# A change to a kernel

A Trainium2 kernel in raw Bass. Each change is traced through the code before it is run; then its result is given, and at the end why.

## The inputs

From the reference program:

~~~python
kernel_name = 'mk_xattn_ffn_d1_seqx_r8_71bc03'
~~~

The reference program's inputs, by name, type and shape:

~~~text
x: float32 [16, 128, 128]
ctx_1024: float32 [16, 128, 128]
L0_xattn_Wq: float32 [8, 64]
L0_xattn_bq: float32 [64]
L0_xattn_Wk: float32 [8, 64]
L0_xattn_bk: float32 [64]
L0_xattn_Wv: float32 [8, 64]
L0_xattn_bv: float32 [64]
L0_xattn_Wo: float32 [1024, 128]
L0_xattn_bo: float32 [128]
L0_ffn_router_w: float32 [128, 8]
L0_ffn_wv: float32 [8, 128, 512]
L0_ffn_sv: float32 [8, 1, 512]
L0_ffn_w: float32 [8, 128, 512]
L0_ffn_s: float32 [8, 1, 512]
L0_ffn_w1: float32 [8, 512, 128]
L0_ffn_s1: float32 [8, 1, 128]
~~~

## The kernel

This version passes the check below. Parts that the changes do not touch are left out, as marked.

~~~python
from contextlib import ExitStack
import concourse.bass as bass
from concourse import mybir
ALU = mybir.AluOpType
ACT = mybir.ActivationFunctionType
AX_X = mybir.AxisListType.X
F32 = mybir.dt.float32
I32 = mybir.dt.int32
U32 = mybir.dt.uint32
P = 128
NT = 16
G = 4
NG = NT // G
H = 16
HD = 8
DK = 64
E = 8
F = 512
FC = F // P
TOP = 2
ROWW = P + 2
TOKENS = NT * P
REGION = TOKENS + P
TILES = (TOP * TOKENS + E * (P - 1)) // P
SPARE = TOP * G
assert SPARE >= TILES - TOP * TOKENS // P
EARLY_G = NG // 2
EARLY = -(-(TOP * TOKENS * EARLY_G // NG - E * (P - 1)) // P)
MID_G = NG - 1
MID = -(-(TOP * TOKENS * MID_G // NG - E * (P - 1)) // P)
MIDDLE = MID - EARLY
LEFT = TILES - MID
assert REGION % P == 0
ROWS = E * REGION + SPARE * P
NOWHERE = 1 << 20
XB = 12
EPS = 1e-5
SCALE = DK ** -0.5
def xattn_moe_kernel(nc, x, ctx, Wq, bq, Wk, bk, Wv, bv, Wo, bo, router_w, wv, sv, w, s, w1, s1, out):
    stack = ExitStack()
    with stack:
        def sb(name, shape, dt=F32):
            return stack.enter_context(nc.sbuf_tensor(name, shape, dt))
        def sem(name):
            return stack.enter_context(nc.semaphore(name))
        bank = [stack.enter_context(nc.psum_tensor(f"bank{i}", [P, 512], F32)) for i in range(8)]
        halves = {"at": 256}
        def in_bank7(*shape):
            many = 1
            for n in shape:
                many *= n
            at = slice(halves["at"], halves["at"] + many)
            halves["at"] += many
            assert halves["at"] <= 512
            if len(shape) == 1:
                return bank[7][:, at]
            return bank[7][:, at].rearrange("p (a b) -> p a b", a=shape[0])
        expert_col, best = in_bank7(G, E), in_bank7(G)
        r_sum, r_inv, place = in_bank7(G), in_bank7(G), in_bank7(TOP, G)
        routed = nc.dram_tensor("routed", [ROWS, ROWW], F32, kind="Internal").ap()
        expert_out = nc.dram_tensor("expert_out", [TOP * TOKENS, P], F32, kind="Internal").ap()
        ident = sb("ident", [P, P])
        ones = sb("ones", [P, P])
        before = sb("before", [P, P])
        head_mask = sb("head_mask", [P, H])
        minus_half = sb("minus_half", [P, NT])
        eps = sb("eps", [P, NT])
        pause_dve, pause_act = sb("pause_dve", [P, 2]), sb("pause_act", [P, 1])
        expert_no = sb("expert_no", [P, G, E])
        keep = sb("keep", [P, E, G + 1])
        tile_edges = sb("tile_edges", [P, E, NT])
        tile_no = sb("tile_no", [P, TILES, E])
# ... lines 73 to 95 left out
        mv = sb("mv", [P, NT, 2])
        rstd = sb("rstd", [P, NT])
        shift = sb("shift", [P, NT])
        vtmp = sb("vtmp", [P, NT])
        xn = sb("xn", [P, 2, P])
        xnT = sb("xnT", [P, G, P])
        qk = sb("qk", [P, 2, HD, H * H])
        neg_max = sb("neg_max", [P, 2, H])
        scoresT = sb("scoresT", [P, 2, P])
        shifted = sb("shifted", [P, 2, H, H])
        probs = sb("probs", [P, 2, H, H])
        rowsum = sb("rowsum", [P, 2, H])
        rowinv = sb("rowinv", [P, 2, H])
        pv = sb("pv", [P, 2, H, H, HD])
        zT = sb("zT", [P, 2, P])
        mv2 = sb("mv2", [P, NT, 2])
        vtmp2 = sb("vtmp2", [P, G])
        centre2 = sb("centre2", [P, G])
        root_p = sb("root_p", [P, G])
        sum2 = sb("sum2", [P, NT])
        squares = sb("squares", [P, 2, P])
        rstd2 = sb("rstd2", [P, G])
        shift2 = sb("shift2", [P, G])
        rows_of = [sb(f"rows{b}", [P, G, TOP, ROWW]) for b in range(3)]
        dest = sb("dest", [P, NT, TOP])
# ... lines 121 to 168 left out
        ld_ctx = [sem(f"ld_ctx{g}") for g in range(NG)]
        ld_wv, ld_wg, ld_gs, ld_w1, ld_s1 = (sem(n) for n in ("ld_wv", "ld_wg", "ld_gs", "ld_w1", "ld_s1"))
        pool_set = sem("pool_set")
        setup_pe, setup_dve, setup_step = sem("setup_pe"), sem("setup_dve"), sem("setup_step")
        ln1_mv, ln1_rstd, ln1_shift = sem("ln1_mv"), sem("ln1_rstd"), sem("ln1_shift")
        ln1_eps, ln1_centre = sem("ln1_eps"), sem("ln1_centre")
        ln1_stats = sem("ln1_stats")
        ctx_turned = sem("ctx_turned")
        xn_ready, xnT_psum, xnT_ready = sem("xn_ready"), sem("xnT_psum"), sem("xnT_ready")
        q_psum, qk_ready = sem("q_psum"), sem("qk_ready")
        sT_psum, sT_ready = sem("sT_psum"), sem("sT_ready")
        s_psum, max_ready, s_shifted = sem("s_psum"), sem("max_ready"), sem("s_shifted")
        p_ready, sum_ready, inv_ready, p_normed = (sem(n) for n in ("p_ready", "sum_ready", "inv_ready", "p_normed"))
        pv_pool, pv_dve = sem("pv_pool"), sem("pv_dve")
        zT_psum, zT_ready, o_psum, x2_ready = (sem(n) for n in ("zT_psum", "zT_ready", "o_psum", "x2_ready"))
        sv_ready, bias_psum = sem("sv_ready"), sem("bias_psum")
        w1_scaled = sem("w1_scaled")
        mean2_ready = sem("mean2_ready")
        mv2_ready, eps2_ready, rstd2_ready, centre2_ready, shift2_ready = (
            sem(n) for n in ("mv2_ready", "eps2_ready", "rstd2_ready", "centre2_ready", "shift2_ready"))
        xn2_ready, carry_ready, meta_ready = sem("xn2_ready"), sem("carry_ready"), sem("meta_ready")
        rows_ready, xn2T_psum, xn2T_ready, logits_psum = (
            sem(n) for n in ("rows_ready", "xn2T_psum", "xn2T_ready", "logits_psum"))
        logits_shifted, logits_exp, picked_ready, gates_ready, rank_psum, pos_ready = (
            sem(n) for n in ("logits_shifted", "logits_exp", "picked_ready", "gates_ready", "rank_psum", "pos_ready"))
# ... lines 194 to 205 left out
        CHUNKS = [(0, 4), (4, 4), (8, 4), (12, 3), (15, 1)]
        got_rows = [sem(f"got_rows{n}") for n in range(len(CHUNKS))]
        pair_sum, fin_ready, stored = sem("pair_sum"), sem("fin_ready"), sem("stored")
        POOL_SET, EPS_SET = 17, 8
        SHARES = {3: 4, 6: 8, 7: 6, 10: 8, 11: 6}
        assert sum(SHARES.values()) == E * FC
        AHEAD = 2
        POOL_KEYS = 11
        NORM, LOGITS, PLACES = 6, 7, 8
        EARLY_TABLE = EARLY_G * G + 3
        POOL_TILES = NT - 2
        def sends(n):
            return {9: 2, 10: 3, 11: 5, 12: G * TOP} if n < EARLY_G - 1 else {9: 2, 11: G * TOP}
        def tile_at(g, j, lag):
            t = g * G + (AHEAD + j - lag)
            if isinstance(t, int) and not 0 <= t < NT:
                return None
            return t, (AHEAD + j - lag) % 2
        def quarter_of(j, lag):
            return (AHEAD + j - lag) % G
        def q_bank(b):
            return bank[1 + 4 * b]
        def group_at(g, j, lag):
            if (AHEAD + j - lag) % G:
                return None
            n = g + (AHEAD + j - lag) // G
            return None if isinstance(n, int) and not 0 <= n < NG else (n,)
        def picked_at(n):
            return picked_of[n % 2][:, :, 1:].rearrange("p e t -> p t e")
        def carry_at(n):
            return picked_of[n % 2][:, :, 0]
        def set_of(n):
            return (0, 1, 0, 2)[n]
        def second_on(t):
            return not isinstance(t, int) or t >= 2
        def first_on(t):
            return not isinstance(t, int) or t >= 1
        STEADY = range(-G, NT - AHEAD)
        def got_of(t0, many):
            return got[t0 // G][:, t0 % G * TOP * P:(t0 % G + many) * TOP * P].rearrange("p (t n) -> p t n", t=many)
        def values(eng, t, b, g0, g1):
            many = g1 - g0
            keys = ctx_sb[:, t, :].rearrange("p (g i) -> p g i", g=H)
            return eng.tensor_tensor(pv[:, b, g0:g1, :, :],
                                     probs[:, b, :, g0:g1].rearrange("p h g -> p g h").unsqueeze(3).to_broadcast([P, many, H, HD]),
                                     keys[:, g0:g1, :].unsqueeze(2).to_broadcast([P, many, H, HD]), ALU.mult)
        def landed(eng, n):
            for half in scattered[n]:
                eng.wait_ge(half, 16 * G * TOP // 2)
        full = (TILES - 3) // XB
        assert TILES - 3 == full * XB
        def ffn_steps(eng, ffn, first):
            for k in range(first, XB):
                ffn(0, k)
            with eng.Fori(1, full) as i:
                for k in range(XB):
                    ffn(i, k)
            for k in range(2):
                ffn(full, k)
        def y_bank(t, c):
            return bank[5] if isinstance(t, int) and t == 1 else bank[5 + c % 2]
        def ffn_tile(i, k, ahead, stages):
            if ahead not in stages:
                return None
            c = 1 + k + ahead
            if isinstance(i, int) and not 0 <= i * XB + c < TILES:
                return None
            return i * XB + c, c, i
        def uses(i, c):
            return i + (c // XB + 1)
        def experts_of(eng, table, at, many):
            table(eng.tensor_tensor_scan(tile_end[:, :], ones[:, 0:E], n_tiles[:, :], 0.0, ALU.mult, ALU.add))
            table(eng.tensor_tensor(passed[:, 0:many, :], tile_no[:, 0:many, :],
                                    tile_end[:, :].unsqueeze(1).to_broadcast([P, many, E]), ALU.is_ge))
            table(eng.tensor_reduce(tile_e[:, at], passed[:, 0:many, :], AX_X, ALU.add))
            table(eng.tensor_scalar(w_off[:, at], tile_e[:, at], float(E - 1), float(F), ALU.min, ALU.mult))
            table(eng.tensor_scalar(s_off[:, at], tile_e[:, at], float(E - 1), float(P), ALU.min, ALU.mult))
        def jumps_of(eng, table, at, many):
            table(eng.tensor_tensor(jumps[:, 0:many, :], passed[:, 0:many, :],
                                    jump[:, :].unsqueeze(1).to_broadcast([P, many, E]), ALU.mult))
            table(eng.tensor_reduce(tile_row[:, at], jumps[:, 0:many, :], AX_X, ALU.add))
        twice = lambda w: w.unsqueeze(1).to_broadcast([w.shape[0], 2, DK])
        SMALL = ((q9[0:HD, :], Wq), (k9[0:HD, :], Wk), (q9[HD:HD + 1, :], bq.unsqueeze(0)),
                 (v9[0:HD, :].rearrange("p (a v) -> p a v", a=2), twice(Wv)), (k9[HD:HD + 1, :], bk.unsqueeze(0)),
                 (v9[HD:HD + 1, :].rearrange("p (a v) -> p a v", a=2), twice(bv.unsqueeze(0))))
        with nc.Block() as block:
            @block.sync
            def _(sp):
# ... lines 294 to 312 left out
                def load(i, c):
                    if not (isinstance(i, int) and i == 0):
                        sp.wait_ge(y_sent[c], 16 * i)
                    r0 = sp.value_load(row_off[0:1, bass.ds(i * XB + c, 1)], min_val=0, max_val=ROWS - P)
                    sp.dma_start(xs[:, c, :], routed[bass.ds(r0, P), :]).then_inc(xs_loaded[c], 16)
                blocks = routed[0:E * REGION, :].rearrange("(e q) w -> e q w", e=E)
                for n in range(NG):
                    rows = blocks[:, n * G * P:(n + 1) * G * P, :].rearrange("e (p r) w -> p e (r w)", p=P)
                    sp.dma_start(rows, pad_rows[:, :, :].rearrange("p r w -> p (r w)").unsqueeze(1).to_broadcast([P, E, G * ROWW])).then_inc(
                        prefilled[n], 16)
                sp.wait_ge(early_ready, 1)
# ... lines 324 to 357 left out
            def _(pool):
                last_row, last_dest = pool.to_reg(ROWS - 1), pool.to_reg(TOP * TOKENS - 1)
                steps = [0]
                def built(ins):
                    steps[0] += 1
                    ins.then_inc(pool_set, 1)
                    pool.wait_ge(pool_set, steps[0])
# ... lines 365 to 391 left out
                def spare_tile(n):
                    r0 = E * REGION + n * P
                    pool.dma_start(routed[r0:r0 + P, :], pad_rows[:, 0, :]).then_inc(spared, 16)
                for g in range(NG):
# ... lines 396 to 403 left out
                    pool.wait_ge(ln1_rstd, g + 1)
                    pool.tensor_tensor(vtmp[:, at], mv[:, at, 0], rstd[:, at], ALU.mult).then_inc(ln1_centre, 1)
                    pool.wait_ge(ln1_centre, g + 1)
                    pool.tensor_tensor(shift[:, at], ones[:, at], vtmp[:, at], ALU.subtract).then_inc(ln1_shift, 1)
                def second_rstd(n, first=0, end=G, done=None):
                    done = n + 1 if done is None else done
                    at, of = slice(n * G + first, n * G + end), slice(first, end)
                    pool.wait_ge(mean2_ready, n * G + end)
                    pool.tensor_tensor(centre2[:, of], mv2[:, at, 0], root_p[:, of], ALU.mult).then_inc(centre2_ready, 1)
                    pool.wait_ge(mv2_ready, n * G + end)
                    pool.tensor_tensor(vtmp2[:, of], mv2[:, at, 1], eps[:, of], ALU.add).then_inc(eps2_ready, 1)
                    pool.wait_ge(eps2_ready, done)
                    pool.tensor_tensor(rstd2[:, of], vtmp2[:, of], minus_half[:, of], ALU.pow).then_inc(rstd2_ready, 1)
                    pool.wait_ge(rstd2_ready, done)
                    pool.wait_ge(centre2_ready, done)
                    pool.tensor_tensor(shift2[:, of], centre2[:, of], rstd2[:, of], ALU.mult).then_inc(shift2_ready, 1)
                def step(g, j):
                    if a := group_at(g, j, NORM):
                        second_rstd(a[0])
                    a = tile_at(g, j, 1)
                    if a and a[0] < POOL_TILES:
                        t, b = a
                        if t % G == 0:
                            pool.wait_ge(ld_ctx[t // G], 16)
                        pool.wait_ge(p_normed, t + 1)
                        if second_on(t):
                            pool.wait_ge(zT_psum, t - 1)
                        values(pool, t, b, 0, POOL_KEYS).then_inc(pv_pool, 1)
                    for lag in range(PLACES + 1, PLACES + 1 + G):
                        if a := group_at(g, j, lag):
                            to_send = sends(a[0])
                            if lag in to_send:
                                scatters(a[0], max([0] + [to_send[m] for m in to_send if m < lag]), to_send[lag])
                def scatters(n, first, end):
                    if first == 0:
                        pool.wait_ge(prefilled[n], 16)
                        pool.wait_ge(rows_ready, (n + 2) * TOP)
                        pool.wait_ge(meta_ready, (n + 1) * 2)
                        pool.wait_ge(pos_ready, n + 2)
                    rows, pos = rows_of[set_of(n)], pos_of[set_of(n)]
# ... lines 444 to 453 left out
                def table(ins):
                    done[0] += 1
                    ins.then_inc(pool_table, 1)
                    pool.wait_ge(pool_table, done[0])
                def left_table(after_mid):
                    pool.wait_ge(mid_ready if after_mid else early_ready, 1)
                    most = float(MIDDLE if after_mid else EARLY)
                    table(pool.tensor_scalar(early_end[:, 1:], tile_end[:, :], most, None, ALU.min))
                    if after_mid:
                        table(pool.tensor_tensor(early[:, 0:E], early[:, 0:E], early_end[:, 1:], ALU.add))
                        table(pool.tensor_tensor(early[:, 0:E], early[:, 0:E], early_end[:, 0:E], ALU.subtract))
                    else:
                        table(pool.tensor_tensor(early[:, 0:E], early_end[:, 1:], early_end[:, 0:E], ALU.subtract))
                    table(pool.tensor_scalar(jump_left[:, :], early[:, 1:], float(P), float(REGION), ALU.mult, ALU.add))
                    pool.tensor_scalar(left_no[:, :], tile_no[:, 0:LEFT, 0], early[:, 0:1], None,
                                       ALU.add).then_inc(left_ready, 1)
# ... lines 470 to 488 left out
            def _(act):
# ... lines 490 to 495 left out
                act.dma_start(wo_sb[:, :, :], Wo.rearrange("(c p) n -> p c n", p=P)).then_inc(ld_wo, 16)
                act.dma_start(out_bias[HD:HD + 1, :], bo.unsqueeze(0)).then_inc(ld_bo, 16)
                act.dma_start(sv_rows[:, :], sv.rearrange("e a (c p) -> (e a c) p", p=P)).then_inc(ld_sv, 16)
                act.dma_start(router[:, :], router_w).then_inc(ld_router, 16)
                def turn(g):
                    at = slice(g * G, g * G + G)
                    act.wait_ge(ld_ctx[g], 16)
                    nc.scalar.copy(ctx_ig[:, at, :, :],
                                   ctx_sb[:, at, :].rearrange("p t (h i) -> p t i h", h=H)).then_inc(ctx_turned, 1)
                def load_gelu():
                    nc.scalar.activation(pause_act[:, :], eps[:, 0:1], ACT.Gelu_apprx_tanh)
                def step(g, j):
# ... lines 508 to 530 left out
                    if a := tile_at(g, j, -2):
                        t, b = a
                        act.wait_ge(xnT_psum, t + 1)
                        if t >= G:
                            act.wait_ge(s_psum, t - (G - 1))
                        nc.scalar.copy(xnT[:, quarter_of(j, -2), :], bank[0][:, 0:P]).then_inc(xnT_ready, 1)
                    if g * G + j in SHARES:
                        value_scales(g * G + j)
# ... lines 539 to 546 left out
                def value_scales(now):
                    if now == min(SHARES):
                        act.wait_ge(ld_w1, 16)
                        act.wait_ge(sv_ready, 1)
                    first = sum(SHARES[n] for n in SHARES if n < now)
                    for c in range(first, first + SHARES[now]):
                        chunk = w1_sb[:, c * P:c * P + P]
                        nc.scalar.activation(chunk, chunk, ACT.Copy, scale=sv_col[:, c:c + 1]).then_inc(w1_scaled, 1)
                def first_normed(t):
                    if t % G == 0:
                        act.wait_ge(ln1_shift, t // G + 1)
                    if second_on(t):
                        act.wait_ge(xnT_psum, t - 1)
                    nc.scalar.activation(xn[:, t % 2, :], x_sb[:, t, :], ACT.Identity, scale=rstd[:, t:t + 1],
                                         bias=shift[:, t:t + 1]).then_inc(xn_ready, 1)
                def z_turned(t):
                    if t == 0:
                        act.wait_ge(bias_psum, 1)
                        nc.scalar.copy(bias_col[:, :], bank[6][:, 64:65])
                    act.wait_ge(zT_psum, t + 1)
                    if second_on(t):
                        act.wait_ge(o_psum, t - 1)
                    nc.scalar.copy(zT[:, t % 2, :], bank[4][:, 0:P]).then_inc(zT_ready, 1)
                def residual(t):
                    act.wait_ge(o_psum, t + 1)
                    nc.scalar.activation(x_sb[:, t, :], bank[4][:, P:2 * P], ACT.Copy,
                                         accum_out=sum2[:, t:t + 1]).then_inc(x2_ready, 1)
                def second_mean(t):
                    act.wait_ge(x2_ready, t + 1)
                    nc.scalar.activation(mv2[:, t, 0:1], sum2[:, t:t + 1], ACT.Copy,
                                         scale=-float(P) ** -1.5).then_inc(mean2_ready, 1)
                def second_squares(t):
                    act.wait_ge(mean2_ready, t + 1)
                    nc.scalar.activation(squares[:, t % 2, :], x_sb[:, t, :], ACT.Square, scale=float(P) ** -0.5,
                                         bias=mv2[:, t, 0:1], accum_out=mv2[:, t, 1:2]).then_inc(mv2_ready, 1)
                def gates_in(n):
                    rows, gates = rows_of[set_of(n)], gates_of[set_of(n)]
                    act.wait_ge(gates_ready, n + 1)
                    nc.scalar.copy(rows[:, :, :, P + 1], gates[:, :, :]).then_inc(meta_ready, 1)
                def exponentials(t):
                    act.wait_ge(s_shifted, t + 1)
                    if second_on(t):
                        act.wait_ge(pv_pool, t - 1)
                        act.wait_ge(pv_dve, t - 1)
                    nc.scalar.activation(probs[:, t % 2, :, :], shifted[:, t % 2, :, :], ACT.Exp).then_inc(p_ready, 1)
                def normed(n, first=0, end=G, done=None):
                    act.wait_ge(shift2_ready, n + 1 if done is None else done)
                    act.wait_ge(rows_ready, (n + 1) * TOP)
                    act.wait_ge(xn2T_psum, n + 1)
                    for m in range(first, end):
                        t = n * G + m
                        nc.scalar.activation(xn2[:, m, :], x_sb[:, t, :], ACT.Identity, scale=rstd2[:, m:m + 1],
                                             bias=shift2[:, m:m + 1]).then_inc(xn2_ready, 1)
                def turned(n):
                    act.wait_ge(xn2T_psum, n + 2)
                    act.wait_ge(logits_psum, n + 1)
                    nc.scalar.copy(xn2T[:, :, :].rearrange("p t n -> p (t n)"), bank[6][:, :]).then_inc(xn2T_ready, 1)
                def rows_but_gates(n):
                    act.wait_ge(xn2_ready, n * G + G)
                    rows = rows_of[set_of(n)]
                    rows_i = rows[:, :, :, :].bitcast(I32)
                    if n == 2:
                        landed(act, 0)
                    for k in range(TOP):
                        nc.scalar.copy(rows[:, :, k, 0:P], xn2[:, :, :]).then_inc(rows_ready, 1)
                    nc.scalar.copy(rows_i[:, :, :, P], dest[:, bass.ds(n * G, G), :]).then_inc(meta_ready, 1)
                def logits_exponentials(n):
                    act.wait_ge(logits_shifted, n + 1)
                    nc.scalar.activation(r3[:, :, :], r2[:, :, :], ACT.Exp).then_inc(logits_exp, 1)
                def value_weights(t, c):
                    if isinstance(t, int) and t == 0:
                        act.wait_ge(early_ready, 1)
                        act.wait_ge(ld_wv, 16)
                    if isinstance(t, int) and t == EARLY:
                        act.wait_ge(mid_ready, 1)
                    if not isinstance(t, int) and c == MID - XB:
                        act.wait_ge(table_ready, 1)
                    at = act.value_load(w_off[0:1, bass.ds(t, 1)], min_val=0, max_val=(E - 1) * F)
                    if second_on(t):
                        act.wait_ge(val_psum, t - 1)
                    nc.scalar.copy(v_tile[:, c % 2, :], v_sb[:, bass.ds(at, F)]).then_inc(v_tile_ready, 1)
                def rows_turned(t, c):
                    act.wait_ge(xsT_psum, t + 1)
                    nc.scalar.copy(xsT[:, c % 2, :], bank[0][:, 0:P]).then_inc(xsT_ready, 1)
                def gelu(t, c):
                    act.wait_ge(gate_psum, t + 1)
                    if second_on(t):
                        act.wait_ge(hid_ready, t - 1)
                    nc.scalar.activation(act_sb[:, c % 2, :], bank[1 + c % 2][:, :],
                                         ACT.Gelu_apprx_tanh).then_inc(act_ready, 1)
                def ffn(i, k):
                    if a := ffn_tile(i, k, 2, (2,)):
                        value_weights(*a[:2])
                        rows_turned(*a[:2])
                    if a := ffn_tile(i, k, 1, (1,)):
                        gelu(*a[:2])
# ... lines 643 to 690 left out
            def _(pe):
                pe.sem_inc(logits_psum, 1)
                pe.sem_inc(xn2T_psum, 1)
                def keep_warm(many):
                    for _ in range(many):
                        nc.tensor.matmul(bank[7][:, 0:P], ident[:, :], ident[:, :], start=True, stop=True)
# ... lines 697 to 700 left out
                nc.tensor.transpose(bank[0][0:DK, 16:17 + HD], k9[:, :], ident[0:HD + 1, 0:HD + 1])
                nc.tensor.transpose(bank[0][:, 32:33 + HD], v9[:, :], ident[0:HD + 1, 0:HD + 1]).then_inc(setup_pe, 1)
                keep_warm(6)
                pe.wait_ge(setup_dve, 1)
                nc.tensor.matmul(bank[1][:, 0:HD + 1], qT_rep[:, :, :].rearrange("p h i -> p (h i)"), kT[:, :],
                                 start=True, stop=True)
                nc.tensor.matmul(bank[1][:, 16:17 + HD], bq_rep[:, :], kT[:, :], start=True, stop=True).then_inc(setup_pe, 1)
                keep_warm(4)
                pe.wait_ge(setup_dve, 2)
                def value_product():
                    pe.wait_ge(ld_sv, 16)
                    nc.tensor.transpose(bank[6][:, 0:E * FC], sv_rows[:, :], ident[0:E * FC, 0:E * FC])
                    pe.wait_ge(ld_wo, 16)
                    many = 2 * HD + 1
                    for c in range(HD):
                        mm = nc.tensor.matmul(bank[4][:, c * many:(c + 1) * many], wo_sb[:, c, :], wv2[:, :],
                                              start=True, stop=True)
                    mm.then_inc(setup_pe, 1)
                def value_turned():
                    pe.wait_ge(setup_dve, 4)
                    nc.tensor.transpose(bank[7][:, 0:P], o_projT[:, :], ident[:, :])
                    nc.tensor.transpose(bank[7][0:HD, P:2 * P], out_biasT[:, :], ident[:, :]).then_inc(setup_pe, 1)
                def step(g, j):
                    t_now = g * G + j
                    if a := tile_at(g, j, -1):
                        t, b = a
                        pe.wait_ge(xnT_ready, t + 1)
                        if second_on(t):
                            pe.wait_ge(qk_ready, t - 1)
                        elif t == 0:
                            pe.wait_ge(setup_dve, 3)
                        nc.tensor.matmul(q_bank(b)[:, 0:P], xnT[:, quarter_of(j, -1), :],
                                         q_proj[:, 0:HD, :].rearrange("p i h -> p (i h)"),
                                         start=True, stop=True).then_inc(q_psum, 1)
                    if isinstance(g, int) and (g, j) == (-1, AHEAD):
                        value_product()
                    if a := tile_at(g, j, -2):
                        t, b = a
                        pe.wait_ge(xn_ready, t + 1)
                        if first_on(t):
                            pe.wait_ge(xnT_ready, t)
                        nc.tensor.transpose(bank[0][:, 0:P], xn[:, b, :], ident[:, :]).then_inc(xnT_psum, 1)
                        if isinstance(t, int) and t < 2:
                            keep_warm(2)
                    if a := tile_at(g, j, 0):
                        t, b = a
                        if first_on(t):
                            pe.wait_ge(sT_ready, t)
                        pe.wait_ge(qk_ready, t + 1)
                        for c in range(2):
                            part = bank[2][:, c * P:(c + 1) * P]
# ... lines 752 to 784 left out
                def value_sum(t):
                    if not first_on(t):
                        pe.wait_ge(sv_ready, 1)
                        pe.wait_ge(ld_bo, 16)
                        nc.tensor.matmul(bank[6][:, 64:65], out_bias[:, :], ones[0:HD + 1, 0:1],
                                         start=True, stop=True).then_inc(bias_psum, 1)
                    pe.wait_ge(pv_dve, t + 1)
                    if t < POOL_TILES:
                        pe.wait_ge(pv_pool, t + 1)
                    if first_on(t):
                        pe.wait_ge(x2_ready, t)
                    for key in range(H):
                        if t == NT - 1 and key == H // 2:
                            pe.wait_ge(pv_dve, NT + 1)
                        mm = nc.tensor.matmul(bank[4][:, 0:P], pv[:, t % 2, key, :, :].rearrange("p h i -> p (h i)"), ident[:, :],
                                              start=(key == 0), stop=(key == H - 1), is_transpose=True)
                    mm.then_inc(zT_psum, 1)
                def output_sum(t):
                    pe.wait_ge(zT_ready, t + 1)
                    o = bank[4][:, P:2 * P]
                    nc.tensor.matmul(o, zT[:, t % 2, :], o_proj[:, :], start=True, stop=False)
                    nc.tensor.matmul(o, bias_col[:, :].to_broadcast([P, P]), ident[:, :], start=False, stop=False,
                                     is_transpose=True)
                    nc.tensor.matmul(o, ident[:, :], x_sb[:, t, :], start=False, stop=True).then_inc(o_psum, 1)
                def second_turn(n):
                    pe.wait_ge(xn2T_ready, n + 1)
                    for m in range(G):
                        pe.wait_ge(xn2_ready, n * G + (m + 1))
                        mm = nc.tensor.transpose(bank[6][:, m * P:m * P + P], xn2[:, m, :], ident[:, :])
                    mm.then_inc(xn2T_psum, 1)
                def router_product(n):
                    pe.wait_ge(xn2T_ready, n + 2)
                    pe.wait_ge(pos_ready, n + 1)
                    if n >= EARLY_G:
                        pe.wait_ge(counts_read, n - EARLY_G + 1)
                    for m in range(G):
                        mm = nc.tensor.matmul(bank[7][:, m * E:m * E + E], xn2T[:, m, :], router[:, :],
                                              start=True, stop=True)
                    mm.then_inc(logits_psum, 1)
                def places(n):
                    pe.wait_ge(picked_ready, n + 1)
                    rank = bank[7][:, 64:64 + G * E]
                    nc.tensor.matmul(rank, before[:, :], picked_at(n), start=True, stop=False)
                    nc.tensor.matmul(rank, ones[:, :], runs[:, :, 0:G].rearrange("p e t -> p t e"),
                                     start=False, stop=True).then_inc(rank_psum, 1)
                def counts(groups):
                    pe.wait_ge(carry_ready, groups)
                    pe.wait_ge(pos_ready, groups + 1)
                    nc.tensor.matmul(bank[7][:, 128:128 + E], ones[:, :], carry_at(groups), start=True, stop=True).then_inc(counts_psum, 1)
                found = {}
                def weights_of(t, c):
                    if isinstance(t, int) and t in (0, EARLY):
                        pe.wait_ge(early_ready if t == 0 else mid_ready, 1)
                    if not isinstance(t, int) and c == MID - XB:
                        pe.wait_ge(table_ready, 1)
                    return pe.value_load(w_off[0:1, bass.ds(t, 1)], min_val=0, max_val=(E - 1) * F)
                def turn_rows(t, c, r):
                    pe.wait_ge(xs_loaded[c % XB], uses(r, c) * 16)
                    if first_on(t):
                        pe.wait_ge(xsT_ready, t)
                    nc.tensor.transpose(bank[0][:, 0:P], xs[:, c % XB, 0:P], ident[:, :]).then_inc(xsT_psum, 1)
                def products(t, c, ahead=True, halves=(0, 1)):
                    pe.wait_ge(g_tile_ready, t + 1)
# ... lines 848 to 878 left out
                def ffn(i, k):
                    if a := ffn_tile(i, k, 2, (2,)):
                        turn_rows(*a)
                    if a := ffn_tile(i, k, 1, (1,)):
                        products(*a[:2], ahead=k + 1 < XB)
                    if a := ffn_tile(i, k, 0, (0,)):
                        down(*a[:2])
# ... lines 886 to 918 left out
            def _(dve):
                v = nc.vector
                chain = [0]
                def small(ins):
                    chain[0] += 1
                    ins.then_inc(setup_step, 1)
                    dve.wait_ge(setup_step, chain[0])
# ... lines 926 to 931 left out
                def statistics(g):
                    dve.wait_ge(ld_x[g], 16)
                    for t in range(g * G, g * G + G):
                        v.bn_stats(stats[:, t, :], x_sb[:, t, :]).then_inc(ln1_stats, 1)
                    for t in range(g * G, g * G + G):
                        dve.wait_ge(ln1_stats, t + 1)
                        v.bn_aggr(mv[:, t, :], stats[:, t, :]).then_inc(ln1_mv, 1)
# ... lines 939 to 956 left out
                v.scalar_tensor_tensor(q_proj[:, :, :], bank[1][:, 16:17 + HD].unsqueeze(2).to_broadcast([P, HD + 1, H]),
                                       SCALE / P, q_proj[:, :, :], ALU.mult, ALU.add).then_inc(setup_dve, 1)
                for n in range(1, 2):
                    statistics(n)
                def projection_parts():
                    dve.wait_ge(setup_pe, 3)
                    parts = bank[4][:, 0:HD * (2 * HD + 1)].rearrange("p (c n) -> p c n", c=HD)
                    v.tensor_copy(o_projT[:, :].rearrange("p (c n) -> p c n", c=HD), parts[:, :, 0:2 * HD])
                    v.tensor_copy(out_biasT[:, :], parts[:, :, 2 * HD]).then_inc(setup_dve, 1)
                def output_projection():
                    dve.wait_ge(setup_pe, 4)
                    v.tensor_copy(out_bias[0:HD, :], bank[7][0:HD, P:2 * P])
                    v.tensor_copy(expert_col, expert_no[:, :, :])
                    v.tensor_copy(o_proj[:, :], bank[7][:, 0:P])
                    v.tensor_copy(sv_col[:, :], bank[6][:, 0:E * FC]).then_inc(sv_ready, 1)
                CHAIN = 15
                def step(g, j):
                    if a := tile_at(g, j, 0):
                        t, b = a
                        if isinstance(t, int) and t in (0, G):
                            dve.wait_ge(ctx_turned, 1 if t == 0 else NG)
                        dve.wait_ge(q_psum, t + 1)
                        if second_on(t):
                            dve.wait_ge(sT_psum, t - 1)
                        v.tensor_tensor(qk[:, b, :, :].rearrange("p i (h g) -> p i h g", h=H),
                                        q_bank(b)[:, 0:P].rearrange("p (i h) -> p i h", i=HD).unsqueeze(3).to_broadcast([P, HD, H, H]),
                                        ctx_ig[:, t, :, :].unsqueeze(2).to_broadcast([P, HD, H, H]),
                                        ALU.mult).then_inc(qk_ready, 1)
                    if a := tile_at(g, j, 1):
                        if a[0] == 0:
                            projection_parts()
                            for n in range(2, NG):
                                statistics(n)
                        maximum(a[0])
                        if a[0] == 1:
                            output_projection()
                    if a := group_at(g, j, PLACES):
                        choices(a[0])
# ... lines 995 to 1001 left out
                        early_counts()
                def maximum(t):
                    b = t % 2
                    dve.wait_ge(s_psum, t + 1)
                    scores = bank[3][:, 0:H * H].rearrange("p (h g) -> p h g", h=H)
                    v.tensor_reduce(neg_max[:, b, :], scores, AX_X, ALU.max, negate=True).then_inc(max_ready, 1)
                    dve.wait_ge(max_ready, t + 1)
                    if second_on(t):
                        dve.wait_ge(p_ready, t - 1)
                    v.tensor_tensor(shifted[:, b, :, :], scores,
                                    neg_max[:, b, :].unsqueeze(2).to_broadcast([P, H, H]), ALU.add).then_inc(s_shifted, 1)
                def value_share(t, first=POOL_KEYS, end=H):
                    dve.wait_ge(p_normed, t + 1)
                    if second_on(t):
                        dve.wait_ge(zT_psum, t - 1)
                    values(v, t, t % 2, first, end).then_inc(pv_dve, 1)
                def normalise(t):
                    b = t % 2
                    dve.wait_ge(p_ready, t + 1)
                    v.tensor_reduce(rowsum[:, b, :], probs[:, b, :, :], AX_X, ALU.add).then_inc(sum_ready, 1)
                    dve.wait_ge(sum_ready, t + 1)
                    v.reciprocal(rowinv[:, b, :], rowsum[:, b, :]).then_inc(inv_ready, 1)
                    dve.wait_ge(inv_ready, t + 1)
                    v.tensor_tensor(probs[:, b, :, :], probs[:, b, :, :],
                                    rowinv[:, b, :].unsqueeze(2).to_broadcast([P, H, H]), ALU.mult).then_inc(p_normed, 1)
                def wide(x):
                    return x.unsqueeze(2).to_broadcast
                def choices(n):
                    logits = bank[7][:, 0:G * E].rearrange("p (t e) -> p t e", t=G)
                    dve.wait_ge(logits_psum, n + 2)
                    v.memset(pause_dve[:, 1:2], 0.0)
                    for m in range(G):
                        v.max(top8[:, m, :], logits[:, m, :]).then_inc(route_step, 1)
                    dve.wait_ge(route_step, n * CHAIN + 4)
                    v.tensor_copy(best, top8[:, :, 0]).then_inc(route_step, 1)
                    v.tensor_tensor(r2[:, :, 0:E], logits, wide(top8[:, :, 0])([P, G, E]), ALU.subtract)
                    dve.wait_ge(route_step, n * CHAIN + 5)
                    v.tensor_tensor(r2[:, :, E:], top8[:, :, 0:TOP], wide(best)([P, G, TOP]),
                                    ALU.subtract).then_inc(logits_shifted, 1)
                    for m in range(G):
                        v.max_index(order[:, m, :], top8[:, m, :], logits[:, m, :]).then_inc(route_step, 1)
                    dve.wait_ge(route_step, n * CHAIN + 9)
                    v.tensor_tensor(pick[:, :, :, :], expert_col.unsqueeze(1).to_broadcast([P, TOP, G, E]),
                                    order[:, :, 0:TOP].rearrange("p t k -> p k t").unsqueeze(3).to_broadcast([P, TOP, G, E]),
                                    ALU.is_equal).then_inc(route_step, 1)
                    dve.wait_ge(route_step, n * CHAIN + 10)
                    v.tensor_reduce(picked_at(n), pick[:, :, :, :].rearrange("p k t e -> p t e k"),
                                    AX_X, ALU.add).then_inc(route_step, 1)
                    dve.wait_ge(route_step, n * CHAIN + 11)
                    v.tensor_tensor_scan(runs[:, :, :].rearrange("p e t -> p (e t)"),
                                         keep[:, :, :].rearrange("p e t -> p (e t)"),
                                         picked_of[n % 2][:, :, :].rearrange("p e t -> p (e t)"),
                                         0.0, ALU.mult, ALU.add).then_inc(picked_ready, 1)
                    v.tensor_reduce(carry_at(n + 1), picked_of[n % 2][:, :, :], AX_X, ALU.add).then_inc(carry_ready, 1)
                def positions(n):
# ... lines 1057 to 1063 left out
                    v.tensor_tensor(slot_of[:, :, :, :], pick[:, :, :, :],
                                    rank.unsqueeze(1).to_broadcast([P, TOP, G, E]), ALU.mult).then_inc(route_step, 1)
                    dve.wait_ge(route_step, n * CHAIN + 12)
                    v.reciprocal(r_inv, r_sum).then_inc(route_step, 1)
                    dve.wait_ge(route_step, n * CHAIN + 14)
                    v.tensor_reduce(place, slot_of[:, :, :, :], AX_X, ALU.add).then_inc(route_step, 1)
                    v.tensor_tensor(gates[:, :, :], r3[:, :, E:], wide(r_inv)([P, G, TOP]), ALU.mult).then_inc(gates_ready, 1)
                    dve.wait_ge(route_step, n * CHAIN + 15)
                    v.tensor_copy(pos[:, :, :], place).then_inc(pos_ready, 1)
                    dve.wait_ge(carry_ready, n + 1)
                tab = [0]
                def table(ins):
                    tab[0] += 1
                    ins.then_inc(table_step, 1)
                    dve.wait_ge(table_step, tab[0])
                in_bank = bank[7][:, 128:128 + E]
                most = EARLY_G * G
                def early_counts():
                    dve.wait_ge(counts_psum, 1)
                    v.tensor_tensor(over[:, :, 0:most], in_bank.unsqueeze(2).to_broadcast([P, E, most]),
                                    tile_edges[:, :, 1:most + 1], ALU.is_ge).then_inc(counts_read, 1)
                def early_table():
                    at = slice(0, EARLY)
                    dve.wait_ge(counts_read, 1)
                    table(v.tensor_reduce(n_tiles[:, :], over[:, :, 0:most], AX_X, ALU.add))
                    table(v.tensor_scalar(jump[:, :], n_tiles[:, :], -float(P), float(REGION), ALU.mult, ALU.add))
                    experts_of(v, table, at, EARLY)
                    jumps_of(v, table, at, EARLY)
                    v.scalar_tensor_tensor(row_off[:, at], tile_no[:, at, 0], float(P), tile_row[:, at],
                                           ALU.mult, ALU.add).then_inc(early_ready, 1)
                def tiles_after(stage, edges, compare, read=None):
                    many = edges.stop - edges.start
# ... lines 1096 to 1107 left out
                def rows_after(at, many, ready):
                    jumps_of(v, table, at, many)
                    v.scalar_tensor_tensor(row_off[:, at], left_no[:, 0:many], float(P), tile_row[:, at],
                                           ALU.mult, ALU.add).then_inc(ready, 1)
                middle, late = slice(EARLY, MID), slice(MID, TILES)
                def mid_table():
                    tiles_after(1, slice(1, MID_G * G + 1), ALU.is_ge, counts_read)
                    experts_of(v, table, middle, MIDDLE)
                    rows_after(middle, MIDDLE, mid_ready)
                def late_tiles():
                    tiles_after(2, slice(0, NT), ALU.is_gt)
                def late_experts():
                    experts_of(v, table, late, LEFT)
                def late_rows():
                    rows_after(late, LEFT, table_ready)
                def gate_weights(t, c):
                    if isinstance(t, int) and t == 0:
                        dve.wait_ge(early_ready, 1)
                        dve.wait_ge(ld_wg, 16)
                        dve.wait_ge(ld_gs, 16)
                    at = dve.value_load(w_off[0:1, bass.ds(t, 1)], min_val=0, max_val=(E - 1) * F)
                    if second_on(t):
                        dve.wait_ge(gate_psum, t - 1)
                    v.tensor_tensor(g_tile[:, c % 2, :], g_sb[:, bass.ds(at, F)], g_scale[:, bass.ds(at, F)],
                                    ALU.mult).then_inc(g_tile_ready, 1)
                def hidden(t, c):
                    dve.wait_ge(val_psum, t + 1)
                    dve.wait_ge(act_ready, t + 1)
                    if second_on(t):
                        dve.wait_ge(y_psum, t - 1)
                    v.tensor_tensor(hid[:, c % 2, :], bank[3 + c % 2][:, :], act_sb[:, c % 2, :],
                                    ALU.mult).then_inc(hid_ready, 1)
                def gated(t, c):
                    if isinstance(t, int) and t == 0:
                        dve.wait_ge(ld_s1, 16)
                    off = dve.value_load(s_off[0:1, bass.ds(t, 1)], min_val=0, max_val=(E - 1) * P)
                    dve.wait_ge(y_psum, t + 1)
                    v.scalar_tensor_tensor(yo[:, c % XB, :], y_bank(t, c)[:, 0:P], xs[:, c % XB, P + 1:P + 2],
                                           s1_sb[:, bass.ds(off, P)], ALU.mult, ALU.mult).then_inc(yo_ready, 1)
                def ffn(i, k):
                    if a := ffn_tile(i, k, 2, (2,)):
                        gate_weights(*a[:2])
                    if a := ffn_tile(i, k, 1, (1,)):
                        hidden(*a[:2])
                    if a := ffn_tile(i, k, 0, (0,)):
                        gated(*a[:2])
# ... lines 1154 to 1197 left out
_INS = ['x', 'ctx_1024', 'L0_xattn_Wq', 'L0_xattn_bq', 'L0_xattn_Wk', 'L0_xattn_bk', 'L0_xattn_Wv', 'L0_xattn_bv',
        'L0_xattn_Wo', 'L0_xattn_bo', 'L0_ffn_router_w', 'L0_ffn_wv', 'L0_ffn_sv', 'L0_ffn_w', 'L0_ffn_s',
        'L0_ffn_w1', 'L0_ffn_s1']
_OUTS = [((16, 128, 128), 'float32')]
def kernel(**inputs):
# ... lines 1203 to 1208 left out
    for name in _INS:
        a = _np.ascontiguousarray(inputs[name])
        arrays[f"in_{name}_dram"] = a
        args.append(nc.dram_tensor(f"in_{name}_dram", a.shape, _mybir.dt.from_np(a.dtype), kind="ExternalInput").ap())
    for i, (shape, dtype) in enumerate(_OUTS):
        dt = _mybir.dt.from_np(_np.dtype(dtype))
        args.append(nc.dram_tensor(f"out_{i}_dram", shape, dt, kind="ExternalOutput").ap())
# ... lines 1216 to 1220 left out
~~~

## The check

Each version is built for the chip and then run in the instruction-level simulator with its race detector on. The run must end, and the outputs must be finite and agree with the reference within bounds. A version can fail by a data race, a semaphore race, a deadlock, NaN or inf, wrong values, a read of memory that it has not written, or a refusal by the build. The simulator fills memory that was never written with NaN and refuses most reads of bytes that still belong to an earlier tile.

## Change 1, to the kernel above

~~~diff
--- before.py
+++ after.py
@@ -56,6 +56,7 @@
                 return bank[7][:, at]
             return bank[7][:, at].rearrange("p (a b) -> p a b", a=shape[0])
         expert_col, best = in_bank7(G, E), in_bank7(G)
+        rowinv = [in_bank7(H) for _ in range(2)]
         r_sum, r_inv, place = in_bank7(G), in_bank7(G), in_bank7(TOP, G)
         routed = nc.dram_tensor("routed", [ROWS, ROWW], F32, kind="Internal").ap()
         expert_out = nc.dram_tensor("expert_out", [TOP * TOKENS, P], F32, kind="Internal").ap()
@@ -105,7 +106,6 @@
         shifted = sb("shifted", [P, 2, H, H])
         probs = sb("probs", [P, 2, H, H])
         rowsum = sb("rowsum", [P, 2, H])
-        rowinv = sb("rowinv", [P, 2, H])
         pv = sb("pv", [P, 2, H, H, HD])
         zT = sb("zT", [P, 2, P])
         mv2 = sb("mv2", [P, NT, 2])
@@ -178,7 +178,8 @@
         q_psum, qk_ready = sem("q_psum"), sem("qk_ready")
         sT_psum, sT_ready = sem("sT_psum"), sem("sT_ready")
         s_psum, max_ready, s_shifted = sem("s_psum"), sem("max_ready"), sem("s_shifted")
-        p_ready, sum_ready, inv_ready, p_normed = (sem(n) for n in ("p_ready", "sum_ready", "inv_ready", "p_normed"))
+        p_ready, sum_ready, inv_ready, p_normed, share_normed = (
+            sem(n) for n in ("p_ready", "sum_ready", "inv_ready", "p_normed", "share_normed"))
         pv_pool, pv_dve = sem("pv_pool"), sem("pv_dve")
         zT_psum, zT_ready, o_psum, x2_ready = (sem(n) for n in ("zT_psum", "zT_ready", "o_psum", "x2_ready"))
         sv_ready, bias_psum = sem("sv_ready"), sem("bias_psum")
@@ -243,11 +244,16 @@
         STEADY = range(-G, NT - AHEAD)
         def got_of(t0, many):
             return got[t0 // G][:, t0 % G * TOP * P:(t0 % G + many) * TOP * P].rearrange("p (t n) -> p t n", t=many)
-        def values(eng, t, b, g0, g1):
+        def keys_from(t):
+            return POOL_KEYS if t < POOL_TILES else 0
+        def shares(t):
+            many = H - keys_from(t)
+            return bank[2 + t % 2][:, 2 * P:2 * P + H * many].rearrange("p (h g) -> p h g", h=H)
+        def values(eng, t, b, g0, g1, weights):
             many = g1 - g0
             keys = ctx_sb[:, t, :].rearrange("p (g i) -> p g i", g=H)
             return eng.tensor_tensor(pv[:, b, g0:g1, :, :],
-                                     probs[:, b, :, g0:g1].rearrange("p h g -> p g h").unsqueeze(3).to_broadcast([P, many, H, HD]),
+                                     weights.rearrange("p h g -> p g h").unsqueeze(3).to_broadcast([P, many, H, HD]),
                                      keys[:, g0:g1, :].unsqueeze(2).to_broadcast([P, many, H, HD]), ALU.mult)
         def landed(eng, n):
             for half in scattered[n]:
@@ -428,7 +434,7 @@
                         pool.wait_ge(p_normed, t + 1)
                         if second_on(t):
                             pool.wait_ge(zT_psum, t - 1)
-                        values(pool, t, b, 0, POOL_KEYS).then_inc(pv_pool, 1)
+                        values(pool, t, b, 0, POOL_KEYS, probs[:, b, :, 0:POOL_KEYS]).then_inc(pv_pool, 1)
                     for lag in range(PLACES + 1, PLACES + 1 + G):
                         if a := group_at(g, j, lag):
                             to_send = sends(a[0])
@@ -1011,19 +1017,24 @@
                     v.tensor_tensor(shifted[:, b, :, :], scores,
                                     neg_max[:, b, :].unsqueeze(2).to_broadcast([P, H, H]), ALU.add).then_inc(s_shifted, 1)
                 def value_share(t, first=POOL_KEYS, end=H):
-                    dve.wait_ge(p_normed, t + 1)
+                    dve.wait_ge(share_normed, t + 1)
                     if second_on(t):
                         dve.wait_ge(zT_psum, t - 1)
-                    values(v, t, t % 2, first, end).then_inc(pv_dve, 1)
+                    start = keys_from(t)
+                    values(v, t, t % 2, first, end, shares(t)[:, :, first - start:end - start]).then_inc(pv_dve, 1)
                 def normalise(t):
                     b = t % 2
                     dve.wait_ge(p_ready, t + 1)
                     v.tensor_reduce(rowsum[:, b, :], probs[:, b, :, :], AX_X, ALU.add).then_inc(sum_ready, 1)
                     dve.wait_ge(sum_ready, t + 1)
-                    v.reciprocal(rowinv[:, b, :], rowsum[:, b, :]).then_inc(inv_ready, 1)
+                    v.reciprocal(rowinv[b], rowsum[:, b, :]).then_inc(inv_ready, 1)
                     dve.wait_ge(inv_ready, t + 1)
-                    v.tensor_tensor(probs[:, b, :, :], probs[:, b, :, :],
-                                    rowinv[:, b, :].unsqueeze(2).to_broadcast([P, H, H]), ALU.mult).then_inc(p_normed, 1)
+                    start = keys_from(t)
+                    if start:
+                        v.tensor_tensor(probs[:, b, :, 0:start], probs[:, b, :, 0:start],
+                                        rowinv[b].unsqueeze(2).to_broadcast([P, H, start]), ALU.mult).then_inc(p_normed, 1)
+                    v.tensor_tensor(shares(t), probs[:, b, :, start:],
+                                    rowinv[b].unsqueeze(2).to_broadcast([P, H, H - start]), ALU.mult).then_inc(share_normed, 1)
                 def wide(x):
                     return x.unsqueeze(2).to_broadcast
                 def choices(n):
~~~

### Trace

1. Hunks in order.
 - `rowinv = [in_bank7(H) for _ in range(2)]` takes two pieces of 16 columns in bank 7. They sit between `best` and `r_sum`.
 - The SBUF `rowinv` goes.
 - A semaphore `share_normed` is added beside `p_normed`.
 - `keys_from`, `shares` and a `weights` argument of `values` are added. `shares(t)` is a view of bank 2 or bank 3, from column 256.
 - The pool's `values` call passes `probs[:, b, :, 0:POOL_KEYS]`.
 - `value_share` waits on `share_normed` and reads `shares(t)`.
 - `normalise` writes `rowinv[b]` in bank 7, then scales keys 0..10 in place (`p_normed`) and the rest into `shares(t)` (`share_normed`).

2. Does bank 7 hold it? `halves["at"]` starts at 256. `expert_col` takes 32 columns (to 288), `best` 4 (292), `rowinv` 16+16 (324), `r_sum` 4 (328), `r_inv` 4 (332) and `place` 8 (340). The assert allows 512, and every piece is fp32, so space is no issue.

3. Shape of `shares`. For t = 0..13, `keys_from` is 11 and many = 5, so the columns are 256 to 256+80 = 336. For t = 14 and 15 (POOL_TILES = 14), start = 0 and many = 16, so the columns are 256 to 512, the end of the bank. The views are [P,16,5] or [P,16,16], matching `probs[:, b, :, start:]`. In `value_share`, `first - start` is 0 for the default call at early tiles, and the last tiles index from 0. The shapes agree.

4. Operand legality. `v.reciprocal` reads `rowsum` in SBUF and writes fp32 PSUM. Both multiplications have one SBUF input (`probs`) and one PSUM input (`rowinv[b]`). `values` on the vector engine reads `shares(t)` in PSUM and `ctx_sb` in SBUF. The Trainium skill's PSUM page allows a VectorE instruction at most one PSUM tensor input, and that holds here. The pool still reads only `probs` and `ctx_sb` there, both in SBUF, so GpSimd never touches PSUM.

5. Semaphore counts. `p_normed` gets one increment for each of t = 0..13. The pool waits for `t + 1` only when `a[0] < POOL_TILES`, so at most 14, which is met. `share_normed` gets 16, and `value_share(t)` waits for up to 16. The printed lines show no other waiter on `p_normed`. `exponentials(t)` waits for `pv_pool` at t-1, at most 14, and for `pv_dve`. No wait is starved here.

6. Data order on the vector engine alone. `inv_ready` sits between writing and reading `rowinv`, and `share_normed` sits between writing and reading `shares`. `rowinv[b]` is rewritten at t+2. Its earlier reader, the multiplication into `shares(t)`, increments `share_normed`, which `value_share(t)` waited for. That is closed by `dve.wait_ge(share_normed, t + 1)`.

7. Who else uses banks 2 and 3? The tensor engine writes `part = bank[2][:, c * P:(c + 1) * P]`, columns 0..255, for each tile. Its waits are `pe.wait_ge(sT_ready, t)` and `pe.wait_ge(qk_ready, t + 1)`. `maximum` reads the scores from `bank[3][:, 0:H * H]`, columns 0..255. These columns do not overlap with 256..511, so byte overlap with these accesses is absent. The question is the bank: the PSUM page says that two engines on one bank and quadrant at once collide even at disjoint columns, raising an error and corrupting data. All tiles here span all 128 partitions, so all quadrants are shared.

8. Is that collision ordered away? Take t = 4 for normalisation, hence bank 2. In the step where the vector engine handles tile 5 at lag 0, it issues `qk` of tile 5 and increments `qk_ready` to 6. Then comes `maximum(4)` at lag 1. `normalise(4)` belongs after it, since its exponentials need `s_shifted` 5.
 The tensor engine's transposes for tile 5 into bank 2 wait for `sT_ready` 5 and `qk_ready` 6. Once qk of tile 5 is done, they may run at any moment.
 `normalise(4)` waits for `p_ready` 5, which follows `s_shifted` 5, which needs `s_psum` 5, the scores of tile 4. That is tile 4's chain and says nothing about tile 5's transposes into bank 2.
 In the other direction the tensor engine waits for `qk_ready` 6, which precedes `normalise(4)`. So the write of `shares(4)` in bank 2 and the transposes of tile 5 in bank 2 are unordered by the printed waits. The call of `normalise` is in a left-out part of `step`, but it must come after `maximum(4)`, so qk of tile 5 already precedes it.

9. Could a later wait close it? The next such wait would be `qk_ready` 7 for tile 6, which follows `normalise(4)` only if issued in the next step; it guards tile 6, not tile 5. Also `dve.wait_ge(sT_psum, t - 1)` before qk of tile 6 asks for 5, meaning tile 4's transposes. To order tile 5's transposes before `normalise(4)`, 6 would be needed. Neither direction is closed. `value_share(4)` reading bank 2 itself waits only for `share_normed` 5 and `zT_psum` 3, so a later tile's transposes can meet it too. The scalar engine's copy of bank 2 to `scoresT` for tile 5 (its increment is `sT_ready`, its body left out) would meet the same writes.

10. Odd t: `shares(5)` is in bank 3, where the tensor engine writes the scores of tile 6 after its transposes. The printed lines give `s_psum` waits only for tile 5 before `normalise(5)`, so the same pattern arises there.

11. Bank 7 as well. `router_product(n)` writes columns 0..31 after `xn2T_ready` and `pos_ready`. `places(n)` writes 64..95 after `picked_ready`. `value_turned` writes columns 0..255 after `setup_dve` 4, incremented by `projection_parts` before `maximum(0)`. `normalise(0)` writes `rowinv[0]` in bank 7 afterwards, while only `output_projection`, at tile 1, waits for `setup_pe` 4. The original code guards this bank as a whole: `pe.wait_ge(counts_read, n - EARLY_G + 1)` stands before logits in other columns than those counts. The new accesses add no such wait to the tensor engine.

12. Weighing. Shapes, operands and counts hold. What fails is order between engines on a bank: bank 2 at the first tiles (normalisation of tile 0 against tile 1's transposes) and bank 7 against `value_turned`. Both are early and neither needs an unseen line to arise, though the left-out order in `step` fixes which comes first. No wait can deadlock on the way, and the values are right where no collision occurs. The forecast is a PSUM bank conflict reported as a race.

Verdict before the run: it fails with a data race (chance of passing: 7 in 100).

### Result

The version failed with a data race.

~~~text
PsumBankConflict: PSUM bank conflict (core 0): DVE WRITE(bank7) and the earlier PE WRITE(bank7) both use PSUM bank 7, partitions 0-31, and nothing orders them: the earlier instruction is PE instruction #84 and engine DVE is only synchronized with PE instructions through #61.
Prior Instruction I-2250 :  PE Matmult out=[dt.float32@bank7_set+128:[[512, 8], [1, 128]]] in=[dt.float32@ident_set:[[128, 128], [1, 128]], dt.float32@out_biasT_set:[[8, 128], [1, 8]]] start_tensor_calc=True stop_tensor_calc=True is_transpose=True tile_size=(128, 32) tile_position=(0, 0)  update:S[setup_pe]++1
Current Instruction I-4703 : DVE Reciprocal wait:S[sum_ready]>=1 out=[dt.float32@bank7_set+292:[[512, 128], [1, 16]]] in=[dt.float32@rowsum_set:[[32, 128], [1, 16]]]  update:S[inv_ready]++1
  Fi
~~~

## Trying a fix

Step 11 found this: `rowinv[0]`, the DVE reciprocal at bank7+292, follows PE #84, `value_turned`'s transpose, while DVE knows PE only through #61. Steps 8 to 10 give the same slip for `shares`. Both need banks with an orderable writer: the q banks.

~~~diff
--- before.py
+++ after.py
@@ -57,5 +57,5 @@
             return bank[7][:, at].rearrange("p (a b) -> p a b", a=shape[0])
         expert_col, best = in_bank7(G, E), in_bank7(G)
-        rowinv = [in_bank7(H) for _ in range(2)]
+        rowinv = [bank[1 + 4 * b][:, P:P + H] for b in range(2)]
         r_sum, r_inv, place = in_bank7(G), in_bank7(G), in_bank7(TOP, G)
         routed = nc.dram_tensor("routed", [ROWS, ROWW], F32, kind="Internal").ap()
@@ -249,5 +249,5 @@
         def shares(t):
             many = H - keys_from(t)
-            return bank[2 + t % 2][:, 2 * P:2 * P + H * many].rearrange("p (h g) -> p h g", h=H)
+            return q_bank(t % 2)[:, 2 * P:2 * P + H * many].rearrange("p (h g) -> p h g", h=H)
         def values(eng, t, b, g0, g1, weights):
             many = g1 - g0
@@ -736,4 +736,6 @@
                         elif t == 0:
                             pe.wait_ge(setup_dve, 3)
+                        if t >= G:
+                            pe.wait_ge(pv_dve, t - (G - 1))
                         nc.tensor.matmul(q_bank(b)[:, 0:P], xnT[:, quarter_of(j, -1), :],
                                          q_proj[:, 0:HD, :].rearrange("p i h -> p (i h)"),
@@ -1028,4 +1030,5 @@
                     v.tensor_reduce(rowsum[:, b, :], probs[:, b, :, :], AX_X, ALU.add).then_inc(sum_ready, 1)
                     dve.wait_ge(sum_ready, t + 1)
+                    dve.wait_ge(q_psum, min(t + 3, NT))
                     v.reciprocal(rowinv[b], rowsum[:, b, :]).then_inc(inv_ready, 1)
                     dve.wait_ge(inv_ready, t + 1)
~~~

Tile t's DVE accesses now follow the query product of tile t+2 through `q_psum`, and the product of tile t+4 follows them through `pv_dve`. Columns 128 to 143 and 256 to 511 avoid the product's 0 to 127. The new waits could close a cycle if the left-out step order is unusual, and the first feed-forward tiles reuse banks 1 and 5 at the tail. Passing looks more likely than not. Chance of passing: 72 in 100.

The patched version passed the check.

The run confirms the moved columns with both new waits together; it tested neither wait alone, and the patched version was not run on a chip. The patch cures the fault and keeps `rowinv` and `shares` in PSUM. It adds an order that the change did not have: `normalise(t)` waits for the query product of tile t+2, or of the last tile where there is no tile t+2. That this product and `value_share(t)` fall on the right side of each wait was guessed at left-out lines.

## Why change 1 failed

Two engines on one PSUM bank and quadrant need an order even at disjoint columns: the message and the Trainium skill's PSUM page both say so. Before the change `rowinv` lay in SBUF, where no such rule applies. That page says overlapping accesses raise an error on trn2 and that a colliding VectorE write is mostly dropped, so a run on a chip could end with that error and wrong data whenever the two overlap in time (not run).

The trace in hindsight. The forecast was right. Step 11 decided it: `value_turned` against `rowinv[0]`, with `setup_pe` 4 awaited only at tile 1.
False in step 12: "neither needs an unseen line to arise". The calls of `normalise` and `value_turned` are left out.
Step 9, "Neither direction is closed", rests on the same gap: if `normalise(4)` follows `maximum(5)`, that function's wait for `s_psum` 6 puts tile 5's transposes first, and tile 6's would then be the open question.
The results leave the bank 2 and bank 3 suspicion of steps 7 to 10 unsettled. The patched version does not have it, since `shares` moved to banks 1 and 5.

To carry over. When a vector-engine temporary moves from SBUF into spare columns of a PSUM bank, list every tensor-engine write and every scalar-engine access to that bank in the same quadrants, at any column and setup transposes included, and find the wait that orders each one against each of the temporary's accesses.
